# A change to a kernel

A Trainium2 kernel in raw Bass. Each change is traced through the code before it is run; then its result is given, and at the end why.

## The inputs

From the reference program:

~~~python
kernel_name = 'mk_audio_tower_d1_tok_audfeat4096_r4_b67b80'
~~~

The reference program's inputs, by name, type and shape:

~~~text
x: float32 [32, 256, 256]
L0_tok_W_proj: float32 [1024, 1024]
L0_tok_b_proj: float32 [1024]
L0_tok_ln_g: float32 [1024]
L0_tok_ln_b: float32 [1024]
L0_tok_W_wgen: float32 [1024, 40]
L0_tok_b_wgen: float32 [40]
L0_tok_W_ff: float32 [1024, 1024]
L0_tok_b_ff: float32 [1024]
L0_attn_w_qkv: float32 [1536, 1024]
L0_attn_b_qkv: float32 [1536]
L0_attn_w_o: float32 [1024, 512]
L0_attn_b_o: float32 [1024]
L0_ffn_up: float32 [16, 64, 256]
L0_ffn_down: float32 [16, 256, 64]
L0_ffn_perm: int32 [1024]
~~~

## The kernel

This version passes the check below. Parts that the changes do not touch are left out, as marked.

~~~python
import concourse.bass as bass
from concourse import mybir
from contextlib import ExitStack
BATCH, FRAMES, CHANNELS, STRIDE = 32, 256, 256, 4
SEQ = FRAMES // STRIDE
D = CHANNELS * STRIDE
TOKENS = BATCH * SEQ
P = 128
KB = D // P
N = 512
CH = TOKENS // N
TILES = N // P
TAPS, CONV_HEADS = 5, 8
LOGITS = TAPS * CONV_HEADS
PART = 512
HEAD = 64
PAIRS = PART // P
FF_HEADS, FF_IN, FF_MID = 16, 64, 256
FFB = 2 * FF_MID // P
EPS = 1e-5
# ... lines 21 to 28 stand in the diff
    h0_s = nc.dram_tensor("h0_s", [CH, P, KB * N], F32, kind="Internal").ap()
    h1_s = nc.dram_tensor("h1_s", [CH, P, KB * N], F32, kind="Internal").ap()
    vals_s = nc.dram_tensor("vals_s", [CH, P, PAIRS * N], F32, kind="Internal").ap()
    h2_s = [nc.dram_tensor(f"h2_s{c}", [D, N], F32, kind="Internal").ap() for c in range(CH)]
    stat_s = nc.dram_tensor("stat_s", [2 * CH, 2, N], F32, kind="Internal").ap()
    band_s = nc.dram_tensor("band_s", [CH, UNITS * BAND], F32, kind="Internal").ap()
    ctx = ExitStack()
    with ctx:
        base = (nc.sbuf_base + 63) // 64 * 64
        def place(name, shape, dt, at):
            return nc.alloc_sbuf_tensor_at(name, shape, dt, offset=base + at)
        def sem(name):
            return ctx.enter_context(nc.semaphore(name))
        KIB = 1024
        R1, R2, CONST = 0, 64 * KIB, 128 * KIB
        STAGE = CONST + 7 * KIB
        LNT = STAGE + 8 * KIB
        E = LNT + 10 * KIB
# ... lines 47 to 49 left out
        negs = place("negs", [P, SEQ], F32, CONST + 1024)
        vec = place("vec", [P, VECS], F32, CONST + 1536)
        valid = place("valid", [P, TAPS], F32, CONST + 1984)
        eps = place("eps", [P, 1], F32, CONST + 2016)
        rows = place("rows", [P, KB], I32, CONST + 2048)
        masked = place("masked", [P, SEQ], U8, CONST + 2176)
        maskf = place("maskf", [P, SEQ], F32, LNT)
        wg = place("wg", [P, KB, 2, LOGITS], F32R, CONST + 2304)
        smax = place("smax", [P, 2, TILES], F32, CONST + 4992)
        ssum = place("ssum", [P, 2, TILES], F32, CONST + 5056)
        mx5 = place("mx5", [P, UNITS], F32, CONST + 5120)
        su5 = place("su5", [P, UNITS], F32, CONST + 5248)
        lg5 = place("lg5", [P, UNITS, TAPS], F32, CONST + 5376)
        wk5 = place("wk5", [P, UNITS, TAPS], F32, CONST + 6016)
        rstd4 = place("rstd4", [P, TILES], F32, CONST + 6656)
        stage = place("stage", [P, 4, N], F32, STAGE)
        wg_raw = place("wg_raw", [P, KB, LOGITS], F32, LNT + 6 * KIB)
        wgs = place("wgs", [P, KB, LOGITS], F32, LNT + 8 * KIB)
        c_bc = place("c_bc", [P, LOGITS], F32, CONST + 6688)
        ccol = place("ccol", [P, 1], F32, CONST + 6848)
        diagc = place("diagc", [P, LOGITS], F32, CONST + 6880)
        acc = place("acc", [P, N], F32, LNT)
        sq = place("sq", [P, 2, N], F32, LNT + 2 * KIB)
        vacc = place("vacc", [P, N], F32, LNT + 6 * KIB)
        rstd = place("rstd", [P, N], F32, LNT + 8 * KIB)
        wp_h = place("wp_h", [P, KB, D], F32R, R1)
        wp_l = place("wp_l", [P, KB, D], F32R, R1 + 32 * KIB)
        xa_h = place("xa_h", [P, KB, N], F32R, E)
# ... lines 78 to 87 stand in the diff
        db_next = place("db_next", [P, KB, N], F32, R1 + 16 * KIB)
        db = [db0, db_next, db_next, db_late]
# ... lines 90 to 97 stand in the diff
        mt = place("mt", [P, N], F32, E + 42 * KIB)
        rt = place("rt", [P, N], F32, E + 44 * KIB)
        res = place("res", [P, 2, N], F32, E + 46 * KIB)
        fo = [place(f"fo{i}", [P, N], F32, at)
              for i, at in enumerate((E + 50 * KIB, E + 52 * KIB, LNT + 2 * KIB, LNT + 4 * KIB))]
        sq0 = place("sq0", [P, 2, N], F32, E + 32 * KIB)
        dc = place("dc", [P, KB, N], F32, R1 + 16 * KIB)
        vv = place("vv", [P, TILES, PART], F32, R1)
        wk_h = place("wk_h", [P, KB, PART], F32R, R1 + 32 * KIB)
        wk_l = place("wk_l", [P, KB, PART], F32R, R1 + 48 * KIB)
        wv_h = place("wv_h", [P, KB, PART], F32R, R2)
        wv_l = place("wv_l", [P, KB, PART], F32R, R2 + 16 * KIB)
        wq_h = place("wq_h", [P, KB, PART], F32R, R2 + 32 * KIB)
        wq_l = place("wq_l", [P, KB, PART], F32R, R2 + 48 * KIB)
        xc_h = place("xc_h", [P, KB, N], F32R, E)
        xc_l = place("xc_l", [P, KB, N], F32R, E + 16 * KIB)
        qk = place("qk", [P, 2, N], F32, E + 32 * KIB)
        pr = place("pr", [P, 2, N // 2], F32, E + 40 * KIB)
        pt = place("pt", [P, 2, N // 2], F32, E + 44 * KIB)
        vo = place("vo", [P, N], F32, E + 52 * KIB)
        wo_h = place("wo_h", [P, PAIRS, D], F32R, R2)
        wo_l = place("wo_l", [P, PAIRS, D], F32R, R2 + 16 * KIB)
        vs_h = place("vs_h", [P, PAIRS, N], F32R, R1 + 16 * KIB)
        vs_l = place("vs_l", [P, PAIRS, N], F32R, R1 + 24 * KIB)
        vs = place("vs", [P, PAIRS, N], F32, E + 16 * KIB)
        vs0 = place("vs0", [P, PAIRS, N], F32, LNT)
        h2 = [place(f"h2_{i}", [P, KB, N], F32, E + 32 * i * KIB) for i in range(2)]
        up_f = place("up_f", [P, KB, FF_MID], F32, R1)
        dn_f = place("dn_f", [P, KB * FFB, FF_IN], F32, R1 + 32 * KIB)
        gt = [place(f"gt{i}", [P, FFB, N], F32, at) for i, at in enumerate((R2, R1 + 40 * KIB))]
        hg = place("hg", [P, 2 * KB, N], F32, R2 + 16 * KIB)
        dd = place("dd", [P, KB, N], F32, R2 + 48 * KIB)
        mtd = [place(f"mtd{i}", [P, N], F32, at) for i, at in enumerate((E + 48 * KIB, R2 + 8 * KIB))]
        rtd = [place(f"rtd{i}", [P, N], F32, at) for i, at in enumerate((E + 50 * KIB, R2 + 10 * KIB))]
        bank = [ctx.enter_context(nc.psum_tensor(f"bank{i}", [P, N], F32)) for i in range(8)]
# ... lines 133 to 141 left out
        zero_ok, band_zeroed = sem("zero_ok"), [sem(f"band_zeroed{c}") for c in range(CH)]
        a_ld = [sem(f"a_ld{k}") for k in range(KB)]
        a_hi, a_lo, a_used, a_mm, a_ev = (sem(s) for s in ("a_hi", "a_lo", "a_used", "a_mm", "a_ev"))
# ... lines 145 to 151 left out
        sm5, exp5, skewed = (sem(s) for s in ("sm5", "exp5", "skewed"))
        band_ld = [[sem(f"band_ld{n}{i}") for i in range(2)] for n in range(2)]
        yt_mm, at_mm, yt_ev, ar_ev = (
            sem(s) for s in ("yt_mm", "at_mm", "yt_ev", "ar_ev"))
        cv_mm, cv_hi, cv_lo, ff_mm, ff_ev, ff_add = (
            sem(s) for s in ("cv_mm", "cv_hi", "cv_lo", "ff_mm", "ff_ev", "ff_add"))
# ... lines 158 to 176 left out
        def since(e, s, c, per, k):
            if isinstance(c, int):
                if c * per + k > 0:
                    e.wait_ge(s, c * per + k)
            else:
                e.wait_ge(s, c * per + k)
# ... lines 183 to 190 left out
        def weight_units():
            units = []
            for half in range(2):
                for k in range(KB):
                    cols = slice(half * N, half * N + N)
                    units.append((w_proj[k * P:(k + 1) * P, cols], wp_h[:, k, cols], wp_l[:, k, cols], "v"))
            for half in range(2):
                for k in range(KB):
                    cols = slice(half * N, half * N + N)
                    units.append((w_ff[k * P:(k + 1) * P, cols], wf_h[:, k, cols], wf_l[:, k, cols], "g"))
            for k in range(KB):
                units.append((w_qkv_t[k * P:(k + 1) * P, 2 * PART:3 * PART], wv_h[:, k, :], wv_l[:, k, :], "v"))
            for k in range(KB):
                for col, h, l, who in ((0, wq_h, wq_l, "g" if k < 4 else "v"), (1, wk_h, wk_l, "v")):
                    units.append((w_qkv_t[k * P:(k + 1) * P, col * PART:(col + 1) * PART],
                                  h[:, k, :], l[:, k, :], who))
            for half in range(2):
                for k in range(PAIRS):
                    cols = slice(half * N, half * N + N)
                    units.append((w_o_t[k * P:(k + 1) * P, cols], wo_h[:, k, cols], wo_l[:, k, cols], "g"))
            return units
# ... lines 212 to 217 stand in the diff
            if lo_before[1][upto]:
                e.wait_ge(w_lo_g, lo_before[1][upto])
        def unit_load(e, u):
            if u >= 4:
                who = 0 if units[u - 4][3] == "v" else 1
                e.wait_ge((w_lo_v, w_lo_g)[who], lo_before[who][u - 3])
            src = units[u][0]
            e.dma_start(stage[:, u % 4, :], src).then_inc(stage_ld[u % 4], 16)
        def slot_count(u):
            return 16 * (u // 4 + 1)
        def unit_views(u):
            return stage[:, u % 4, :], units[u][1], units[u][2]
        def unit_hi(act, u):
            act.wait_ge(stage_ld[u % 4], slot_count(u))
            st, h, _ = unit_views(u)
            act.activation(h, st, ACT.Copy).then_inc(w_hi, 1)
        def unit_lo(e, u):
# ... lines 235 to 237 left out
            e.tensor_tensor(l, st, h.bitcast(F32), ALU.subtract)\
# ... lines 239 to 253 left out
        def ln_center_dve(v, L, k, src, dst):
            if k == 0:
                since(v, ln_mean, L, 1, 1)
            v.tensor_tensor(dst, src, bank[LN_BANK][:, :], ALU.subtract).then_inc(ln_d, 1)
# ... lines 258 to 290 left out
        def stat_copy_act(act, L, S):
# ... lines 292 to 294 left out
            act.activation(mean_t[:, :], bank[LN_BANK][:, :], ACT.Copy).then_inc(st_copied, 1)
        def stat_center(e, L, S, k, src):
# ... lines 297 to 300 left out
            e.tensor_tensor(sq[:, k % 2, :], src, mean_t[:, :], ALU.subtract).then_inc(ln_d, 1)
# ... lines 302 to 307 left out
        def stat_var_pe(pe, L, S, b=LN_BANK):
            since(pe, ln_pool, L, 14, 14)
            since(pe, st_copied, S, 1, 1)
            for t in range(TILES):
                if L < CH:
                    tokens = vacc[:, t * P:(t + 1) * P]
                else:
                    tokens = vacc[:, :].rearrange("q (p t) -> q t p", t=TILES)[:, t, :]
                mm = pe.matmul(bank[b][:, t:t + 1], tokens, mean_w[:, 0:1],
                               start=True, stop=True)
            mm.then_inc(ln_var, 1)
        def stat_std_act(act, L, b=LN_BANK):
# ... lines 320 to 323 left out
            act.activation(rstd4[:, :], bank[b][:, 0:TILES], ACT.Sqrt, bias=eps[:, 0:1]).then_inc(ln_std, 1)
        def stat_recip_dve(v, L):
            since(v, ln_std, L, 1, 1)
            v.reciprocal(rstd4[:, :], rstd4[:, :]).then_inc(ln_rstd, 1)
        block = ctx.enter_context(nc.Block())
        @block.sync
        def _(sp):
            for k in range(KB):
                unit_load(sp, U_PROJ + k)
                sp.dma_start(xs[:, k, :], x_t[k * P:(k + 1) * P, 0:N]).then_inc(a_ld[k], 16)
                if k == 3:
                    sp.dma_start(vec[:, :], vecs).then_inc(const_ld, 16)
                    sp.dma_start(rows[:, :], perm).then_inc(const_ld, 16)
            for k in range(KB):
# ... lines 338 to 347 stand in the diff
            def a_load(c):
                for k in range(KB):
                    sp.wait_ge(a_lo, (c - 1) * KB + k + 1)
                    sp.dma_start(xs[:, k, :], x_t[k * P:(k + 1) * P, c * N:(c + 1) * N]).then_inc(a_ld[k], 16)
            def stat_store(S, i):
                if i == 0:
                    sp.wait_ge(st_copied, S + 1)
                    sp.dma_start(stat_s[S, 0:1, :], mean_t[0:1, :]).then_inc(mean_st, 16)
                else:
                    sp.wait_ge(ln_rstd, S + 1 if S < CH - 1 else S + CH + 2)
                    if S < CH - 1:
                        sp.dma_start(stat_s[S, 1].rearrange("(t p) -> p t", p=P), rstd4[:, :],
                                     allow_slow_non_contiguous=True).then_inc(rstd_st, 16)
                    else:
                        sp.dma_start(stat_s[S, 1].rearrange("(p t) -> p t", t=TILES), rstd4[:, :]).then_inc(rstd_st, 16)
            def a_store(c, g):
                sp.wait_ge(a_ev, c * KB + 4 * g + 4)
                sp.dma_start(h0_s[c, :, g * 4 * N:(g + 1) * 4 * N],
                             ho[:, 4 * g:4 * g + 4, :]).then_inc(a_st[g], 16)
            def b_load(n):
                for g in range(2):
                    sp.wait_ge(a_st[g], 16 * (n + 1))
                if n in (1, 3):
                    sp.wait_ge(a_mm, CH * KB)
                elif n == 2:
                    sp.wait_ge(yt_mm, KB * n)
                sp.dma_start(db[n][:, :, :], h0_s[n]).then_inc(b_ld[n], 16)
                if n < CH - 1:
                    sp.wait_ge(mean_st, 16 * (n + 1))
                    sp.wait_ge(rstd_st, 16 * (n + 1))
                    if n > 0:
                        sp.wait_ge(y_scaled, KB * n)
                    sp.dma_start(mt[:, :], stat_s[n, 0].partition_broadcast(P)).then_inc(b_ld[n], 16)
# ... lines 381 to 405 stand in the diff
                    band_zero(c + 1)
                if c == CH - 1:
                    b_load(0)
                if c > 0:
                    stat_store(c - 1, 0)
                    stat_store(c - 1, 1)
                    band_skew(c - 1)
                if c == CH - 1:
                    band_load(0)
                a_store(c, 0)
                a_store(c, 1)
            b_load(1)
            band_load(1)
# ... lines 419 to 461 left out
            def vs_load(c):
                if c == 0:
                    sp.wait_ge(xc_sc, 8 * CH)
                elif c == 1:
# ... lines 466 to 470 left out
            def h2_load(c):
                if c == 0:
                    sp.wait_ge(qk_mm, 8 * CH)
                elif c == 1:
# ... lines 475 to 482 left out
            def vo_store(c, m):
                sp.wait_ge(vo_ev, 8 * c + 2 * m + 2)
                sp.dma_start(vals_s[c, :, m * N:(m + 1) * N], vo[:, :]).then_inc(vo_st, 16)
# ... lines 486 to 501 left out
            for i in range(4):
                heads = slice(i * FF_HEADS // 4, (i + 1) * FF_HEADS // 4)
# ... lines 504 to 540 left out
        def _(g):
# ... lines 542 to 546 left out
            for s in range(P // SEQ):
                part = slice(s * SEQ, (s + 1) * SEQ)
                g.wait_ge(masks_ok, 8 + 2 * s)
                g.affine_select(out=valid[part, :], in_=valid[part, :], compare_op=ALU.is_ge, fill=0.0,
                                base=1 - TAPS, pattern=[[1, TAPS]], channel_multiplier=1).then_inc(masks_ok, 1)
                g.wait_ge(masks_ok, 9 + 2 * s)
                g.affine_select(out=maskf[part, :], in_=maskf[part, :], compare_op=ALU.is_gt, fill=0.0,
                                base=0, pattern=[[1, SEQ]], channel_multiplier=-1).then_inc(masks_ok, 1)
            g.wait_ge(masks_ok, 12)
            g.tensor_copy(masked[:, :], maskf[:, :]).then_inc(masks_ok, 1)
            for part in range(2):
                g.wait_ge(masks_ok, 13 + part)
                g.affine_select(out=fold[:, :], in_=fold[:, :], compare_op=ALU.not_equal, fill=1.0,
                                base=-part * LOGITS, pattern=[[-1, LOGITS]], channel_multiplier=1).then_inc(masks_ok, 1)
            g.memset(zero[:, :], 0.0).then_inc(zero_ok, 1)
            def a_sum(c, ks):
                for k in ks:
                    since(g, a_ev, c, 8, k + 1)
# ... lines 565 to 572 left out
            def b_add(c, m):
                since(g, ff_ev, c, 8, m + 1)
# ... lines 575 to 610 left out
            def gather(n, ks=range(KB)):
                for half in range(2):
                    g.wait_ge(o_st[n % 2][half], 16 * (n // 2 + 1))
# ... lines 614 to 648 left out
        def _(act):
            act.dma_start(wg_raw[:, :, :], w_gen.rearrange("(k p) n -> p k n", p=P)).then_inc(wg_ok, 16)
            def a_high(c, k):
                since(act, a_ld[k], c, 16, 16)
                released(act, c - 1, k, KB, a_used, a_mm)
                act.activation(xa_h[:, k, :], xs[:, k, :], ACT.Copy).then_inc(a_hi, 1)
# ... lines 655 to 659 left out
            def a_evac(c, ms):
                for m in ms:
# ... lines 662 to 664 left out
                        act.wait_ge(yr_lo, 8 * (c - 1) + m + 1)
                    act.wait_ge(a_mm, 8 * c + m + 1)
                    act.activation(ho[:, m, :], bank[m][:, :], ACT.Identity,
                                   bias=vec[:, B_PROJ + m:B_PROJ + m + 1]).then_inc(a_ev, 1)
            def y_high(n, k, src):
                since(act, yr_used, n, 8, k - 1)
                act.activation(yr_h[:, k % 2, :], src[:, k, :], ACT.Copy).then_inc(yr_hi, 1)
            def gate_logits(n):
                since(act, yr_used, n, 8, 8)
                since(act, lgt_mm, n - 1, 1, 1)
                act.activation(lg[:, :], bank[7][0:2 * LOGITS, :], ACT.Copy).then_inc(lg_ev, 1)
            def gate_exp(n):
                since(act, sm5, n, 8, 4)
                act.activation(lg5[:, :, :], lg5[:, :, :], ACT.Exp).then_inc(exp5, 1)
# ... lines 679 to 688 stand in the diff
                act.activation(fo[m % 4][:, :], bank[m][:, :], ACT.Relu,
                               bias=vec[:, B_FF + m:B_FF + m + 1]).then_inc(ff_ev, 1)
            def y_base(n, k):
                since(act, y_scaled, n, 8, k + 1)
                act.activation(db[n][:, k, :], db[n][:, k, :], ACT.Identity,
                               bias=vec[:, LN_B + k:LN_B + k + 1]).then_inc(y_b, 1)
            def y_late(k):
                act.wait_ge(yr_lo, 8 * (CH - 1) + k + 1)
                act.activation(db_late[:, k, :], db_late[:, k, :], ACT.Identity, scale=vec[:, LN_G + k:LN_G + k + 1],
                               bias=vec[:, LN_B + k:LN_B + k + 1]).then_inc(y_b, 1)
            def a_stats(n):
                y_high(n, 0, ho)
                y_high(n, 1, ho)
                y_high(n, 2, ho)
# ... lines 703 to 707 left out
            def a_step(c):
# ... lines 709 to 711 left out
                if c == 0:
                    act.wait_ge(wg_cent, 2)
                    act.activation(wg[:, :, 0, :], wgs[:, :, :], ACT.Copy).then_inc(wg_hi, 1)
# ... lines 715 to 751 left out
            def xc_high(n, k):
                since(act, xc_sc, n, 8, k + 1)
                released(act, n - 1, k, KB, xc_used, qk_mm)
                act.activation(xc_h[:, k, :], dc[:, k, :], ACT.Copy).then_inc(xc_hi, 1)
# ... lines 756 to 803 left out
            def c_softmax_exp(c, m):
                for j in range(2):
                    since(act, s_sub, c, 8, 2 * m + j + 1)
                    act.activation(pr[:, j, :], pr[:, j, :], ACT.Exp).then_inc(s_exp, 1)
            def c_qk(c, m):
                since(act, qk_mm, c, 8, 2 * m + 1)
                since(act, s_mm, c, 8, 2 * m)
                act.activation(qk[:, 0, :], bank[0][:, :], ACT.Identity,
                               bias=vec[:, B_Q + m:B_Q + m + 1]).then_inc(q_ev, 1)
            def c_pt(c, m, b=PT_BANK):
                since(act, pt_mm, c, PAIRS, m + 1)
                since(act, pv_mm, c, PAIRS, m)
                act.activation(pt[:, :, :], bank[b][:, :].rearrange("p (j n) -> p j n", j=2), ACT.Copy).then_inc(pt_ev, 1)
            def c_vals(c, m, banks=PV_BANK):
# ... lines 818 to 824 stand in the diff
                unit_hi(act, u)
            def c_values(c, ts):
                for t in ts:
                    since(act, v_mm, c, 4, t + 1)
                    since(act, pv_mm, c - 1, PAIRS, PAIRS)
                    act.activation(vv[:, t, :], bank[t][:, :], ACT.Copy).then_inc(v_ev, 1)
            def vs_high(c, ks):
                for k in ks:
                    since(act, vs_ld, c, 16, 16)
                    released(act, c - 1, k, PAIRS, vs_used, o_mm)
                    src = vs0 if c == 0 else vs
                    act.activation(vs_h[:, k, :], src[:, k, :], ACT.Copy).then_inc(vs_hi, 1)
            c_values(0, range(TILES))
            for u in range(U_V + 16, U_O):
                unit_hi(act, u)
            c_qk(0, 0)
            def c_step(c, ahead):
                later = not (isinstance(c, int) and c == 0)
                c_softmax_exp(c, 0)
                if later:
                    c_vals(c - 1, PAIRS - 1)
                    c_values(c, range(TILES))
# ... lines 847 to 911 left out
        def _(v):
            def a_low(c, k):
                since(v, a_hi, c, 8, k + 1)
                v.tensor_tensor(xa_l[:, k, :], xs[:, k, :], xa_h[:, k, :].bitcast(F32),
                                ALU.subtract).then_inc(a_lo, 1)
# ... lines 917 to 930 left out
            v.tensor_tensor(wgs[:, :, :], wgs[:, :, :], bank[7][:, 0:LOGITS].unsqueeze(1).to_broadcast([P, KB, LOGITS]),
                            ALU.subtract).then_inc(wg_cent, 1)
# ... lines 933 to 937 left out
            v.tensor_tensor(wg[:, :, 1, :], wgs[:, :, :], wg[:, :, 0, :].bitcast(F32), ALU.subtract).then_inc(wg_lo, 1)
# ... lines 939 to 941 left out
            def y_center(n, k):
                if k == 0:
                    v.wait_ge(b_ld[n], 48)
                v.tensor_tensor(db[n][:, k, :], db[n][:, k, :], mt[:, :], ALU.subtract).then_inc(y_cent, 1)
            def y_scale(n, k):
                since(v, y_cent, n, 8, k + 1)
                v.scalar_tensor_tensor(out=db[n][:, k, :], in0=db[n][:, k, :], scalar=vec[:, LN_G + k:LN_G + k + 1],
                                       in1=rt[:, :], op0=ALU.mult, op1=ALU.mult).then_inc(y_scaled, 1)
            def y_prep(n):
                y_center(n, 0)
                for k in range(KB):
                    if k + 1 < KB:
                        y_center(n, k + 1)
                    y_scale(n, k)
            def y_low(n, k, src):
                since(v, yr_hi, n, 8, k + 1)
                since(v, yr_used, n, 8, k - 1)
                v.tensor_tensor(yr_l[:, k % 2, :], src[:, k, :], yr_h[:, k % 2, :].bitcast(F32),
# ... lines 960 to 966 stand in the diff
                if n < CH - 1:
                    v.wait_ge(ln_rstd, n + 1)
                    v.tensor_tensor(tiled, turned, rstd4[:, :].unsqueeze(2).unsqueeze(3)
                                    .to_broadcast([P, TILES, CONV_HEADS, TAPS]), ALU.mult).then_inc(sm5, 1)
                else:
                    v.tensor_copy(tiled, turned).then_inc(sm5, 1)
                since(v, sm5, n, 8, 1)
                v.wait_ge(wg_lo, 2)
                v.tensor_tensor(tiled, tiled, c_bc[:, :].rearrange("p (h k) -> p h k", k=TAPS).unsqueeze(1)
                                .to_broadcast([P, TILES, CONV_HEADS, TAPS]), ALU.add).then_inc(sm5, 1)
                since(v, sm5, n, 8, 2)
                v.tensor_reduce(mx5[:, :], lg5[:, :, :], AX.X, ALU.max).then_inc(sm5, 1)
                since(v, sm5, n, 8, 3)
                v.tensor_tensor(lg5[:, :, :], lg5[:, :, :], mx5[:, :].unsqueeze(2).to_broadcast(per),
                                ALU.subtract).then_inc(sm5, 1)
# ... lines 982 to 985 left out
                v.tensor_tensor(wk5[:, :, :], lg5[:, :, :], valid[:, :].unsqueeze(1).to_broadcast(per),
                                ALU.mult).then_inc(sm5, 1)
                since(v, sm5, n, 8, 7)
                v.tensor_tensor(wk5[:, :, :], wk5[:, :, :], su5[:, :].unsqueeze(2).to_broadcast(per),
# ... lines 990 to 993 left out
                for k in range(KB):
                    stat_center(v, n, n, k, ho[:, k, :])
                    if k + 3 < KB:
                        y_low(n, k + 3, ho)
                stat_recip_dve(v, n)
                gates(n)
            for c in range(CH):
                if c > 0:
                    a_stats(c - 1)
                if c + 1 < CH:
                    for k in range(KB):
                        a_low(c + 1, k)
            y_prep(0)
# ... lines 1007 to 1017 stand in the diff
                if h > 0:
                    conv_low(0, h - 1)
            def late_sum():
                v.wait_ge(b_ld[CH - 1], 16)
                for k in range(1, KB):
                    if k > 1:
                        v.wait_ge(ln_pool, 14 * (CH - 1) + k - 1)
                    v.tensor_tensor(acc[:, :], db_late[:, 0, :] if k == 1 else acc[:, :], db_late[:, k, :],
                                    ALU.add).then_inc(ln_pool, 1)
            def b_step(c):
                if c == 0:
                    y_prep(1)
                    late_sum()
# ... lines 1031 to 1057 left out
            def xc_low(n, k):
                since(v, xc_hi, n, 8, k + 1)
                since(v, xc_sc, n, 8, k + 1)
                v.tensor_tensor(xc_l[:, k, :], dc[:, k, :], xc_h[:, k, :].bitcast(F32),
                                ALU.subtract).then_inc(xc_lo, 1)
# ... lines 1063 to 1067 left out
            def c_softmax_in(c, m):
                for j in range(2):
                    i = 2 * m + j + 1
                    view = bank[4 + j][:, 0:N // 2].rearrange("p (t n) -> p t n", t=TILES)
                    since(v, s_mm, c, 8, i)
                    v.memset(smax[:, j, :], 0.0)
                    v.copy_predicated(view, masked[:, :].unsqueeze(1).to_broadcast([P, TILES, SEQ]),
                                      negs[:, :].unsqueeze(1).to_broadcast([P, TILES, SEQ])).then_inc(s_masked, 1)
# ... lines 1076 to 1079 left out
                    v.tensor_tensor(pr[:, j, :].rearrange("p (t n) -> p t n", t=TILES), view,
                                    smax[:, j, :].unsqueeze(2).to_broadcast([P, TILES, SEQ]),
                                    ALU.subtract).then_inc(s_sub, 1)
            def c_softmax_out(c, m):
                for j in range(2):
                    i = 2 * m + j + 1
                    view = pr[:, j, :].rearrange("p (t n) -> p t n", t=TILES)
# ... lines 1087 to 1091 left out
                    v.tensor_tensor(view, view, ssum[:, j, :].unsqueeze(2).to_broadcast([P, TILES, SEQ]),
# ... lines 1093 to 1104 left out
            def o_low(c, ks):
                for k in ks:
                    since(v, vs_hi, c, 4, k + 1)
                    src = vs0 if c == 0 else vs
                    v.tensor_tensor(vs_l[:, k, :], src[:, k, :], vs_h[:, k, :].bitcast(F32),
                                    ALU.subtract).then_inc(vs_lo, 1)
# ... lines 1111 to 1152 left out
            def d_prep(n, ks):
                for k in ks:
# ... lines 1155 to 1158 left out
                    v.tensor_tensor(dd[:, k, :], hg[:, hg_block(n) + k, :], mtd[n % 2][:, :],
                                    ALU.subtract).then_inc(d_cent, 1)
# ... lines 1161 to 1182 left out
            def d_add(c, a):
                v.wait_ge(g_used, 32 * c + 4 * a + 4)
                dst = hg[:, hg_block(c) + a, :]
                v.tensor_tensor(dst, bank[4 + a % 2][:, :], dst, ALU.add).then_inc(d_ev, 1)
# ... lines 1187 to 1202 left out
        def _(pe):
            def a_group(c, g, k):
                ms = A_GROUPS[g]
                if k == 0:
                    since(pe, a_ev, c - 1, 8, ms[-1] + 1)
# ... lines 1208 to 1214 left out
                for m in ms:
                    cols = slice(m * P, (m + 1) * P)
                    mm = split3(pe, bank[m][:, :], (wp_h[:, k, cols], wp_l[:, k, cols]),
                                (xa_h[:, k, :], xa_l[:, k, :]), k == 0, k == KB - 1)
                    if k == KB - 1:
                        mm.then_inc(a_mm, 1)
                if g == 2 and k < KB - 1:
                    mm.then_inc(a_used, 1)
            def gate_weights():
# ... lines 1224 to 1227 left out
                for k in range(KB):
                    mm = pe.matmul(bank[7][0:LOGITS, 64:65], wg_raw[:, k, :], vec[:, LN_B + k:LN_B + k + 1],
                                   start=k == 0, stop=k == KB - 1)
                mm.then_inc(wg_mm, 1)
# ... lines 1232 to 1235 left out
            def a_step(c):
                for g in range(3):
                    for k in range(KB):
# ... lines 1239 to 1249 left out
                        if (g, k) == (0, 2):
                            pe.wait_ge(a_ev, 8 * c)
# ... lines 1252 to 1256 left out
            def gate_block(n, k):
                since(pe, yr_lo, n, 8, k + 1)
                if k == 0 and n < CH - 1:
                    pe.wait_ge(a_ev, 8 * (n + 1))
                if k == 0 and n == CH - 1:
                    pe.wait_ge(ff_ev, 8)
                for whole in (True, False) if k == 0 else (False, True):
                    if whole:
                        mm = pe.matmul(bank[7][0:2 * LOGITS, :], wg[:, k, :, :], yr_h[:, k % 2, :],
                                       start=k == 0, stop=k == KB - 1)
                    else:
                        mm = pe.matmul(bank[7][0:LOGITS, :], wg[:, k, 0, :], yr_l[:, k % 2, :],
                                       start=False, stop=False)
                mm.then_inc(yr_used, 1)
            def gate_turn(n):
                since(pe, lg_ev, n, 1, 1)
                for t in range(TILES):
                    mm = pe.matmul(bank[7][:, t * LOGITS:(t + 1) * LOGITS],
                                   lg[:, t * P:(t + 1) * P], fold[0:2 * LOGITS, :], start=True, stop=True)
                mm.then_inc(lgt_mm, 1)
# ... lines 1277 to 1313 stand in the diff
                if g == 0:
                    since(pe, cv_lo, c, 8, k + 1)
                if isinstance(c, int) and c == 0 and g < 2:
                    wait_units(pe, U_FF + KB * g + k + 1)
                for m in ms:
                    cols = slice(m * P, (m + 1) * P)
                    mm = split3(pe, bank[m][:, :], (wf_h[:, k, cols], wf_l[:, k, cols]),
                                (cv_h[:, k, :], cv_l[:, k, :]), k == 0, k == KB - 1)
                    if k == KB - 1:
                        mm.then_inc(ff_mm, 1)
            def b_step(c, ahead):
                LATE = CH - 1
                for i in range(2 * KB):
                    if c == 0 and i == 12:
                        ln_mean_pe(pe, LATE)
                    if c == 1 and i == 1:
                        pe.wait_ge(ff_ev, 8)
                        ln_var_pe(pe, LATE)
                    if not ahead and i == 1:
                        pe.wait_ge(ff_ev, 8 * (CH - 1))
# ... lines 1334 to 1345 left out
                elif c == 1:
                    pe.wait_ge(ln_std, CH)
                    pe.wait_ge(sm5, 8 * LATE + 1)
                elif ahead:
                    pe.wait_ge(ff_ev, 8 * c)
# ... lines 1351 to 1368 left out
            def c_values(c, ts, beside=None):
                if isinstance(c, int) and c == 0:
                    pe.wait_ge(ff_ev, 8 * CH)
                elif 2 in ts:
# ... lines 1373 to 1377 left out
                for k in range(KB):
# ... lines 1379 to 1383 left out
                    for t in ts:
                        cols = slice(t * P, (t + 1) * P)
                        mm = split3(pe, bank[t][:, :], (xc_h[:, k, cols], xc_l[:, k, cols]),
                                    (wv_h[:, k, :], wv_l[:, k, :]), k == 0, k == KB - 1)
                        if k == KB - 1:
                            mm.then_inc(v_mm, 1)
            def c_qk(c, m, beside=None):
# ... lines 1391 to 1393 left out
                elif m == 0:
                    since(pe, q_ev, c - 1, 4, 4)
                    since(pe, k_ev, c - 1, 4, 4)
                cols = slice(m * P, (m + 1) * P)
                for k in range(KB):
# ... lines 1399 to 1402 left out
                    for i, (wh, wl) in enumerate(((wq_h, wq_l), (wk_h, wk_l))):
                        mm = split3(pe, bank[i][:, :], (wh[:, k, cols], wl[:, k, cols]),
                                    (xc_h[:, k, :], xc_l[:, k, :]), k == 0, k == KB - 1)
                        if k == KB - 1:
                            mm.then_inc(qk_mm, 1)
                    if m == PAIRS - 1 and k < KB - 1:
                        mm.then_inc(xc_used, 1)
                    if beside and k == 3:
                        beside()
            def c_scores(c, m):
# ... lines 1413 to 1415 left out
                halves = [slice(HEAD * j, HEAD * j + HEAD) for j in range(2)]
                for u in range(TILES // 2):
                    for s in range(2):
                        for i in range(2):
                            at = (2 * u + i) * P + s * SEQ
                            for j in range(2):
                                mm = pe.matmul(bank[4 + j][halves[i], u * P + s * SEQ:u * P + (s + 1) * SEQ],
                                               qk[halves[j], 0, at:at + SEQ], qk[halves[j], 1, at:at + SEQ],
                                               start=True, stop=True)
                                if (u, s, i) == (1, 1, 1):
                                    mm.then_inc(s_mm, 1)
            def c_turn(c, m, b=PT_BANK):
                for j in range(2):
# ... lines 1429 to 1433 left out
                    for u in range(TILES // 2):
                        at = j * N // 2 + u * P
                        mm = pe.transpose(bank[b][:, at:at + P], pr[:, j, u * P:(u + 1) * P], ident[:, :])
                mm.then_inc(pt_mm, 1)
            def c_mix(c, m, banks=PV_BANK):
# ... lines 1439 to 1441 left out
                halves = [slice(HEAD * j, HEAD * j + HEAD) for j in range(2)]
                for t in range(TILES):
                    for j in range(2):
                        col = m * P + j * HEAD
                        for s in range(2):
                            mm = pe.matmul(bank[banks[s]][halves[j], t * SEQ:(t + 1) * SEQ],
                                           vv[halves[s], t, col:col + HEAD], pt[halves[s], j, t * SEQ:(t + 1) * SEQ],
                                           start=True, stop=True)
                mm.then_inc(pv_mm, 1)
# ... lines 1451 to 1473 left out
            c_values(0, range(TILES))
# ... lines 1475 to 1477 left out
            def o_group(c, g, k):
# ... lines 1479 to 1489 left out
                for m in ms:
                    cols = slice(m * P, (m + 1) * P)
                    mm = split3(pe, bank[m][:, :], (wo_h[:, k, cols], wo_l[:, k, cols]),
                                (vs_h[:, k, :], vs_l[:, k, :]), k == 0, k == PAIRS - 1)
                    if k == PAIRS - 1:
                        mm.then_inc(o_mm, 1)
                if g == 2 and k < PAIRS - 1:
                    mm.then_inc(vs_used, 1)
# ... lines 1498 to 1519 left out
            def ff_up(c, a, blk):
# ... lines 1521 to 1523 left out
                cols = slice(blk * P, (blk + 1) * P)
                halves = [slice(FF_IN * j, FF_IN * (j + 1)) for j in range(2)]
                for j, r in enumerate(halves):
                    mm = pe.matmul(bank[2 * blk + j][:, :], up_f[r, a, cols], dd[r, a, :], start=True, stop=True)
                mm.then_inc(up_mm, 2)
            def ff_down(c, a, i):
# ... lines 1530 to 1532 left out
                side = slice(FF_IN * head, FF_IN * (head + 1))
# ... lines 1534 to 1539 left out
            for blk in range(2):
                if blk == VAR_BANK // 2:
                    pe.wait_ge(ln_std, 3 * CH - 1)
                ff_up(0, 0, blk)
            pe.wait_ge(o_ev, 8 * CH)
            for s in range(CH * KB):
                c, a = divmod(s, KB)
                if s + 1 < CH * KB:
                    for blk in range(2):
                        ff_up((s + 1) // KB, (s + 1) % KB, blk)
                for i in range(FFB):
                    ff_down(c, a, i)
                if s == 1:
                    stat_mean_pe(pe, 3 * CH - 1)
# ... lines 1554 to 1566 stand in the diff
    import numpy as np
    import concourse.bacc as bacc
    from concourse.bass_utils import run_bass_kernel_spmd
    a = {k: np.asarray(v) for k, v in inputs.items()}
    def cols(v):
        return v.reshape(-1, P).T
    arrays = {
        "x_t": a["x"].reshape(TOKENS, D).T,
        "w_proj": a["L0_tok_W_proj"],
        "w_ff": a["L0_tok_W_ff"],
        "w_gen": a["L0_tok_W_wgen"],
        "w_qkv_t": a["L0_attn_w_qkv"].T,
        "w_o_t": a["L0_attn_w_o"].T,
        "up": a["L0_ffn_up"],
        "down": a["L0_ffn_down"],
        "vecs": np.concatenate([cols(a["L0_tok_b_proj"]), cols(a["L0_tok_ln_g"]), cols(a["L0_tok_ln_b"]),
                                cols(a["L0_tok_b_ff"]), cols(a["L0_attn_b_o"]), cols(a["L0_attn_b_qkv"]),
                                cols(np.pad(a["L0_tok_b_wgen"], (0, P - LOGITS)))], axis=1),
        "perm": cols(a["L0_ffn_perm"]),
# ... lines 1586 to 1597 left out
    return np.ascontiguousarray(got).reshape(BATCH, SEQ, D)
~~~

## The check

Each version is built for the chip and then run in the instruction-level simulator with its race detector on. The run must end, and the outputs must be finite and agree with the reference within bounds. A version can fail by a data race, a semaphore race, a deadlock, NaN or inf, wrong values, a read of memory that it has not written, or a refusal by the build. The simulator fills memory that was never written with NaN and refuses most reads of bytes that still belong to an earlier tile.

## Change 1, to the kernel above

~~~diff
--- before.py
+++ after.py
@@ -21,8 +21,9 @@
 MASKED = -10000.0
 B_PROJ, LN_G, LN_B, B_FF, B_O, B_Q, B_K, B_V, B_GEN = 0, 8, 16, 24, 32, 40, 44, 48, 52
 VECS = 53
-BAND = P * (P + 1)
 UNITS = TILES * CONV_HEADS
+ROW = P + TAPS - 1
+BAND = SEQ * (ROW + 1) + SEQ
 def audio_tower(nc, x_t, w_proj, w_ff, w_gen, w_qkv_t, w_o_t, up, down, vecs, perm, *outs):
     F32, F32R, I32, U8 = mybir.dt.float32, mybir.dt.float32r, mybir.dt.int32, mybir.dt.uint8
     ALU, ACT, AX = mybir.AluOpType, mybir.ActivationFunctionType, mybir.AxisListType
@@ -78,10 +79,10 @@
         xa_l = place("xa_l", [P, KB, N], F32R, E + 16 * KIB)
         xs = place("xs", [P, KB, N], F32, R2)
         ho = place("ho", [P, KB, N], F32, R2 + 16 * KIB)
-        zero = place("zero", [P, UNITS * BAND // P // 2], F32, R2 + 48 * KIB)
+        zero = place("zero", [P, UNITS * BAND // P], F32, R2 + 48 * KIB)
         mean_t = place("mean_t", [P, N], F32, E + 52 * KIB)
         db0 = place("db0", [P, KB, N], F32, R2 + 32 * KIB)
-        band0 = place("band0", [P, UNITS, P], F32, R2 + 48 * KIB)
+        band0 = place("band0", [P, UNITS // 2, P], F32, R2 + 48 * KIB)
         wf_h = place("wf_h", [P, KB, D], F32R, R2)
         wf_l = place("wf_l", [P, KB, D], F32R, R2 + 32 * KIB)
         db_late = place("db_late", [P, KB, N], F32, R1)
@@ -90,8 +91,8 @@
         cv_h = place("cv_h", [P, KB, N], F32R, R1 + 32 * KIB)
         cv_l = place("cv_l", [P, KB, N], F32R, R1 + 48 * KIB)
         yt = place("yt", [P, 2, N], F32, E)
-        ar = place("ar", [P, 2, N], F32, E + 8 * KIB)
-        band = place("band", [P, UNITS, P], F32, E + 16 * KIB)
+        ar = place("ar", [P, 2, N // 2], F32, E + 8 * KIB)
+        band = place("band", [P, UNITS // 2, P], F32, E + 16 * KIB)
         yr_h = place("yr_h", [P, 2, N], F32R, E + 32 * KIB)
         yr_l = place("yr_l", [P, 2, N], F32R, E + 36 * KIB)
         lg = place("lg", [2 * LOGITS, N], F32, E + 40 * KIB)
@@ -212,6 +213,10 @@
         units = weight_units()
         U_PROJ, U_FF, U_V, U_QK, U_O, U_END = 0, 16, 32, 40, 56, 64
         lo_before = [[sum(1 for u in units[:n] if u[3] == who) for n in range(len(units) + 1)] for who in "vg"]
+        def one_seq(x, s):
+            return x.rearrange("p (t s q) -> p s t q", s=2, q=SEQ)[:, s]
+        def cv_out(h, s):
+            return bank[CV_BANK + h % 2 * 2 + s][:, 0:N // 2].rearrange("p (t q) -> p t q", q=SEQ)
         def wait_units(e, upto):
             if lo_before[0][upto]:
                 e.wait_ge(w_lo_v, lo_before[0][upto])
@@ -338,10 +343,7 @@
                 unit_load(sp, U_PROJ + KB + k)
             def band_zero(c):
                 sp.wait_ge(zero_ok, 1)
-                half = UNITS * BAND // 2
-                for i in range(2):
-                    sp.dma_start(band_s[c, i * half:(i + 1) * half].rearrange("(p n) -> p n", p=P),
-                                 zero[:, :]).then_inc(band_zeroed[c], 16)
+                sp.dma_start(band_s[c].rearrange("(p n) -> p n", p=P), zero[:, :]).then_inc(band_zeroed[c], 16)
             band_zero(0)
             for u in range(U_FF, U_FF + 4):
                 unit_load(sp, u)
@@ -381,25 +383,28 @@
                     sp.dma_start(rt[:, :], stat_s[n, 1].partition_broadcast(P)).then_inc(b_ld[n], 16)
             def band_skew(n):
                 sp.wait_ge(sm5, n * 8 + 8)
-                sp.wait_ge(band_zeroed[n], 32)
-                dst = band_s[n].rearrange("(u n) -> u n", u=UNITS)[:, 0:P * (P + 1)]
-                dst = dst.rearrange("u (t n) -> t u n", t=P)[:, :, 0:TAPS]
-                sp.dma_start(dst, wk5[:, :, :]).then_inc(skewed, 16)
+                sp.wait_ge(band_zeroed[n], 16)
+                for s in range(2):
+                    dst = band_s[n].rearrange("(u n) -> u n", u=UNITS)[:, s * SEQ:s * SEQ + SEQ * (ROW + 1)]
+                    dst = dst.rearrange("u (q n) -> q u n", q=SEQ)[:, :, 0:TAPS]
+                    sp.dma_start(dst, wk5[s * SEQ:(s + 1) * SEQ, :, :]).then_inc(skewed, 16)
             def band_load(n):
-                sp.wait_ge(skewed, 16 * (n + 1))
+                sp.wait_ge(skewed, 32 * (n + 1))
                 if n == 0:
                     for c in range(CH):
-                        sp.wait_ge(band_zeroed[c], 32)
+                        sp.wait_ge(band_zeroed[c], 16)
                 elif n == 1:
                     sp.wait_ge(a_mm, CH * KB)
                 else:
                     sp.wait_ge(at_mm, n * KB)
-                src = band_s[n].rearrange("(u n) -> u n", u=UNITS)[:, TAPS - 1:TAPS - 1 + P * P]
-                src = src.rearrange("u (p n) -> p u n", p=P)
+                src = band_s[n].rearrange("(u n) -> u n", u=UNITS)[:, TAPS - 1:TAPS - 1 + SEQ * ROW]
+                src = src.rearrange("(m a) (q n) -> a q m n", a=2, q=SEQ)[:, :, :, 0:P]
                 dst = band0 if n == 0 else band
                 for i in range(2):
-                    part = slice(i * UNITS // 2, (i + 1) * UNITS // 2)
-                    sp.dma_start(dst[:, part, :], src[:, part, :]).then_inc(band_ld[n % 2][i], 16)
+                    part = slice(i * UNITS // 4, (i + 1) * UNITS // 4)
+                    for a in range(2):
+                        sp.dma_start(dst[a * SEQ:(a + 1) * SEQ, part, :], src[a][:, part, :])\
+                          .then_inc(band_ld[n % 2][i], 16)
             for c in range(CH):
                 if c + 1 < CH:
                     a_load(c + 1)
@@ -679,10 +684,11 @@
             def turn_evac(n, h):
                 since(act, yt_mm, n, 8, h + 1)
                 since(act, cv_mm, n, 8, h - 1)
-                act.activation(yt[:, h % 2, :], bank[YT_BANK + h % 2][:, :], ACT.Copy).then_inc(yt_ev, 1)
+                act.activation(yt[:, h % 2, :], bank[yt_bank(n, h)][:, :], ACT.Copy).then_inc(yt_ev, 1)
             def conv_high(n, h):
                 since(act, cv_mm, n, 8, h + 1)
-                act.activation(cv_h[:, h, :], bank[CV_BANK + h % 2][:, :], ACT.Copy).then_inc(cv_hi, 1)
+                for s in range(2):
+                    act.activation(one_seq(cv_h[:, h, :], s), cv_out(h, s), ACT.Copy).then_inc(cv_hi, 1)
             def ff_relu(c, m):
                 since(act, ff_mm, c, 8, m + 1)
                 since(act, fo_st[m % 4], c, 32, 16 * (m // 4))
@@ -818,7 +824,7 @@
                 since(act, pv_mm, c, PAIRS, m + 1)
                 since(act, vo_st, c, 64, 16 * m)
                 for s in range(2):
-                    act.activation(vo[:, :].rearrange("p (t s q) -> p s t q", s=2, q=SEQ)[:, s],
+                    act.activation(one_seq(vo[:, :], s),
                                    bank[banks[s]][:, 0:N // 2].rearrange("p (t q) -> p t q", q=SEQ), ACT.Identity,
                                    bias=vec[:, B_V + m:B_V + m + 1]).then_inc(vo_ev, 1)
             for u in range(U_V, U_V + 16):
@@ -960,7 +966,7 @@
                                 ALU.subtract).then_inc(yr_lo, 1)
             def gates(n):
                 since(v, lgt_mm, n, 1, 1)
-                since(v, skewed, n - 1, 16, 16)
+                since(v, skewed, n - 1, 32, 32)
                 per = [P, UNITS, TAPS]
                 tiled = lg5[:, :, :].rearrange("p (h t) k -> p t h k", t=TILES)
                 turned = bank[7][:, 0:TILES * LOGITS].rearrange("p (t h k) -> p t h k", t=TILES, h=CONV_HEADS)
@@ -1007,11 +1013,13 @@
             def band_evac(n, h):
                 since(v, at_mm, n, 8, h + 1)
                 since(v, cv_mm, n, 8, h - 1)
-                v.tensor_copy(ar[:, h % 2, :], bank[AT_BANK + h % 2][:, :]).then_inc(ar_ev, 1)
+                v.tensor_copy(ar[:, h % 2, :], bank[at_bank(n, h)][:, 0:N // 2]).then_inc(ar_ev, 1)
             def conv_low(n, h):
-                since(v, cv_hi, n, 8, h + 1)
-                v.tensor_tensor(cv_l[:, h, :], bank[CV_BANK + h % 2][:, :],
-                                cv_h[:, h, :].bitcast(F32), ALU.subtract).then_inc(cv_lo, 1)
+                for s in range(2):
+                    v.wait_ge(cv_hi, 16 * n + 2 * h + s + 1)
+                    ins = v.tensor_tensor(one_seq(cv_l[:, h, :], s), cv_out(h, s),
+                                          one_seq(cv_h[:, h, :].bitcast(F32), s), ALU.subtract)
+                ins.then_inc(cv_lo, 1)
             for h in range(CONV_HEADS + 1):
                 if h < CONV_HEADS:
                     band_evac(0, h)
@@ -1277,37 +1285,44 @@
             def turn(n, h):
                 if h == 0:
                     pe.wait_ge(y_b, 8 * n + 8)
-                if h < 2:
-                    if n == 0:
-                        pe.wait_ge(a_ev, 8 * CH)
-                    else:
-                        pe.wait_ge(ff_ev, 8 * (n - 1) + 3 + h)
-                else:
-                    pe.wait_ge(yt_ev, 8 * n + h - 1)
+                if h == 0 and n == 0:
+                    pe.wait_ge(a_ev, 8 * CH)
+                elif h == 0:
+                    pe.wait_ge(ff_ev, 8 * (n - 1) + AT_BANKS[0] + 1)
+                elif n > 0:
+                    pe.wait_ge(yt_ev, 8 * n + h)
+                elif h > 1:
+                    pe.wait_ge(yt_ev, h - 1)
                 y, b = db[n], band0 if n == 0 else band
                 for t in range(TILES):
-                    mm = pe.transpose(bank[YT_BANK + h % 2][:, t * P:(t + 1) * P], y[:, h, t * P:(t + 1) * P],
+                    mm = pe.transpose(bank[yt_bank(n, h)][:, t * P:(t + 1) * P], y[:, h, t * P:(t + 1) * P],
                                       ident[:, :])
                 mm.then_inc(yt_mm, 1)
                 if h % 4 == 0:
-                    pe.wait_ge(band_ld[n % 2][h // 4], 16 * (n // 2 + 1))
-                if h >= 2:
-                    since(pe, ar_ev, n, 8, h - 1)
-                for t in range(TILES):
-                    mm = pe.transpose(bank[AT_BANK + h % 2][:, t * P:(t + 1) * P], b[:, h * TILES + t, :],
+                    pe.wait_ge(band_ld[n % 2][h // 4], 32 * (n // 2 + 1))
+                if n > 0 and h > 0:
+                    pe.wait_ge(ar_ev, 8 * n + h)
+                elif h > 1:
+                    pe.wait_ge(ar_ev, h - 1)
+                for u in range(TILES // 2):
+                    mm = pe.transpose(bank[at_bank(n, h)][:, u * P:(u + 1) * P], b[:, h * TILES // 2 + u, :],
                                       ident[:, :])
                 mm.then_inc(at_mm, 1)
             def conv(n, h):
                 if h < 2:
-                    since(pe, ff_ev, n - 1, 8, 5 + h)
+                    since(pe, ff_ev, n - 1, 8, CV_BANK + 2 * h + 2)
                 if h >= 2:
                     since(pe, cv_lo, n, 8, h - 1)
                 since(pe, yt_ev, n, 8, h + 1)
                 since(pe, ar_ev, n, 8, h + 1)
+                halves = [slice(SEQ * i, SEQ * i + SEQ) for i in range(2)]
                 for t in range(TILES):
-                    cols = slice(t * P, (t + 1) * P)
-                    mm = pe.matmul(bank[CV_BANK + h % 2][:, cols], yt[:, h % 2, cols], ar[:, h % 2, cols],
-                                   start=True, stop=True)
+                    for f in range(2):
+                        col = t * P + f * SEQ
+                        for s in range(2):
+                            mm = pe.matmul(bank[CV_BANK + h % 2 * 2 + s][halves[f], t * SEQ:(t + 1) * SEQ],
+                                           yt[halves[s], h % 2, col:col + SEQ],
+                                           ar[halves[s], h % 2, t * SEQ:(t + 1) * SEQ], start=True, stop=True)
                 mm.then_inc(cv_mm, 1)
             def ff_group(c, g, k):
                 ms = A_GROUPS[g]
@@ -1554,13 +1569,17 @@
                 if s == STAT_FROM + KB - 1:
                     stat_var_pe(pe, 3 * CH - 1, 2 * CH - 2)
 A_GROUPS = [(0, 1, 2), (3, 4, 5), (6, 7)]
-YT_BANK, AT_BANK, CV_BANK = 0, 2, 4
+YT_BANKS, AT_BANKS, CV_BANK = (0, 6), (1, 7), 2
 PT_BANK, PT_LAST = 2, 6
 PV_BANK, PV_LAST = (7, 3), (7, 0)
 SUM_SPLIT = 5
 VAR_BANK = 3
 LAST_PREP = {0: (4, 5), 1: (6, 7)}
 PREP_AFTER, STAT_FROM, GATHER_AFTER = 3, 5, 4
+def yt_bank(n, h):
+    return YT_BANKS[h % 2 if n == 0 else 0]
+def at_bank(n, h):
+    return AT_BANKS[h % 2 if n == 0 else 0]
 def hg_block(n):
     return (n + 1) % 2 * KB
 def kernel(**inputs):
~~~

### Trace

1. Hunks in order.
   - `BAND`/`ROW`: ROW = 132, BAND = 64·133+64 = 8576.
   - `zero`, `band0`, `ar`, `band`: new sizes.
   - Helpers `one_seq` and `cv_out`.
   - `band_zero`: one DMA, so `band_zeroed` reaches 16.
   - `band_skew`/`band_load`: two skew DMAs (`skewed` 32 per chunk) and two loads per half (`band_ld` 32).
   - `turn_evac`: bank through `yt_bank`. `conv_high`: two activations, so `cv_hi` gains 16 per chunk.
   - `c_vals`: uses `one_seq`.
   - `gates`: `skewed` wait of 32.
   - `band_evac`/`conv_low`: new banks, halves and `cv_hi` counts.
   - `turn`/`conv`: new waits, banks and 64×64 matmuls.
   - Constants: YT (0,6), AT (1,7), CV_BANK from 4 to 2.

2. Space. `zero` is 32·8576/128 = 2144 floats, 8576 bytes from R2+48 KiB, clear of `db0`, which ends at R2+48 KiB. `band0` is 16·128·4 = 8 KiB over `zero`, and `band_load(0)` waits `band_zeroed[c], 16` for all four chunks. One DMA per chunk now gives 16. `ar` is 2 KiB and `band` 8 KiB, both smaller than before. These sizes fit.

3. Does the skew address the right cells? The write goes to unit offset s·64 + q·133 + k. The load row q starts at 4 + q·132, so the column is s·64 + q + k − 4. For s=0, q=0 the columns are −4..0. A negative column of row q>0 falls into columns 128..131 of row q−1, which `[:, :, :, 0:P]` drops; row 0 falls in bytes before offset 4. For s=1, q=0 the columns are 60..64, and the first four carry zeros through `valid`. Row 63 has columns 59..63 and 123..127. The two skew DMAs never name the same cell. The last write is 64+63·133+4 = 8447 and the last read 4+63·132+127 = 8447, both below 8576. Slices end at 8576 and 8452, which is legal. Addresses agree.

4. Unit layout. `tiled` uses unit h·4+t. `(m a)` with a=2 gives a = t%2 and m = 2h + t//2. `b[:, h * TILES // 2 + u, :]` is 2h+u. The transposed column is u·128 + a·64 + q = t·64+q, and the partition is s·64+j. `conv` multiplies `yt[halves[s], .., t*128+f*64..]` by `ar[halves[s], .., t*64..]`, giving channel half f by token q of sequence s. `cv_out` and `one_seq` put it at t·128+s·64+q. The values are right.

5. Array tiles. Row tile s=0 writes bank CV and s=1 writes bank CV+1. The Trainium skill's PSUM page says different row tiles must not write one bank at once; here they do not. Column halves f share a bank, but in different quadrants. Each product is complete with start=True, so cleared bits lose nothing.

6. Semaphore counts. `skewed`: 32(n+1) in `band_load` and 32n in `gates`; n=0 needs nothing, n=3 waits 96. `band_ld[n%2][i]`: 32 for n=0,1 and 64 for n=2,3. `cv_hi` for n=1, h=3, s=1 is waited at 16+6+1+1 = 24, which is the 24th increment. Whether an omitted line also waits on `cv_hi` cannot be seen; the printed `ff_group` waits on `cv_lo`.

7. ACT against DVE on conv banks. `conv_low` half s waits until the activation of half s is counted. ACT may then read bank CV+1 while DVE reads CV, which are different banks. DVE has one PSUM input and one SBUF input. `cv_lo` sits on the second instruction of a FIFO engine. No conflict appears.

8. Turn banks for n=0. h=0 waits `a_ev` 32, so banks 0, 1, 6, 7 have been evacuated by the last projection chunk. h=2 reuses 0 and 1 after `yt_ev`≥1 and `ar_ev`≥1; h=7 reuses 6 and 7 after 6. For n=1, h=0 waits `ff_ev` 2, which frees banks 0 and 1; h=3 waits `yt_ev` 11 and `ar_ev` 11, so the prior head was copied. `turn_evac(n,h-1)` needs only conv h−3, so no cycle shows.

9. Conv banks at chunk start. n=1, h=0 waits `ff_ev` 4 and writes 2, 3 (m=2,3 copied). h=1 waits 6 and writes 4, 5. h=2 waits `cv_lo` 9, i.e. head 0 done. Even heads use 2, 3 and odd heads 4, 5. Entry is guarded.

10. Conv banks at chunk end: who takes them next? `ff_group(c, 0, k)` has `ms` = (0, 1, 2), so bank 2 is a conv bank now. Its complete wait is `since(pe, cv_lo, c, 8, k + 1)`, plus weight waits for c=0. At k=0 in chunk 0 that is `cv_lo`≥1, only head 0. The k=0 step writes banks 0, 1 and then 2 with start=True. Bank 2 last held head 6 (6%2·2+0+2 = 2).

11. Is head 6's reading ordered before that by something else? The latest conv is `conv(0, 7)`, which waits `cv_lo`≥6 (heads 0 to 5), `yt_ev`≥8 and `ar_ev`≥8. The DVE loop runs `band_evac(0, h)` and then `conv_low(0, h-1)`, so `ar_ev`=8 comes from `band_evac(0,7)`, before `conv_low(0,6)`. So `ar_ev` proves conv_low up to head 5 only. The ACT side of `conv_high(0,6)` is not implied either. `cv_lo`≥7 is first demanded at k=6, far after the k=0 write to bank 2.

12. Was this safe before? The old groups met YT 0,1 and AT 2,3, whose last copies were covered by `conv(0,7)`'s `yt_ev` and `ar_ev` waits. Old CV banks 4,5 belong to group 1, which runs after group 0's k=7 wait of `cv_lo` 8. Moving CV to 2..5 puts bank 2 into group 0 without a matching wait. Banks 3, 4 and 5 stay in group 1 and remain covered.

13. Could omitted lines close it? `b_step`'s omitted lines 1334-1345 and 1351-1368 are unseen. The printed `ff_group` is complete and its k-by-k `cv_lo` wait is only useful if it starts before all heads are ready. No printed line supplies `cv_lo`≥7. The access repeats at the start of each chunk's group 0.

14. Consequence. PE's first write to bank 2 is unordered with DVE's `cv_out(6, 0)` read and perhaps ACT's. The PSUM page demands a semaphore guard by bank and quadrant. If timing actually lost, head 6 of one sequence would be wrong, but the detector reports the missing order first. Nothing earlier in the run was found faulty: layout, counts and sizes hold. Forecast: a data race on PSUM bank 2 between the feed-forward matmul at k=0 and the conv evacuation of head 6. The remaining doubt is a wait in an omitted line.

Verdict before the run: it fails with a data race (chance of passing: 16 in 100).

### Result

The version failed with a data race.

~~~text
PsumBankConflict: PSUM bank conflict (core 0): PE WRITE(bank2) and the earlier Activation READ(bank2) both use PSUM bank 2, partitions 0-31, and nothing orders them: the earlier instruction is Activation instruction #175 and engine PE is only synchronized with Activation instructions through #174.
Prior Instruction I-2064 : ACT Activation wait:S[cv_mm]>=7 out=[dt.float32r@cv_h_91_set+3072:[[4096, 128], [128, 4], [1, 64]]] in=[dt.float32@bank2_set:[[512, 128], [1, 256]], 0, 1, 0] func=ActivationFunctionType.Copy  update:S[cv_hi]++1
Current Instruction I-6522 :  PE Matmult out=[dt.float32@bank2_set:[[512, 128], [1, 512]]] in=[dt.float32r@cv_h_91_set:[[4096, 128], [1, 512]], dt.float32r@wf_h_87_set+256:[[8192, 128], [1, 128]]] start_tensor_calc=True stop_tensor_calc=False tile_size=(128, 128) tile_position=(0, 0) 
~~~

## Trying a fix

Steps 10 and 11 found this: the earlier access is ACT's bank-2 read at `cv_mm` 7, `conv_high(0, 6)` with `s` = 0; PE's write is `ff_group(0, 0, 0)`, set off by `CV_BANK` 2. `cv_lo` 7 in each chunk covers ACT and DVE.

~~~diff
--- before.py
+++ after.py
@@ -1328,5 +1328,5 @@
                 ms = A_GROUPS[g]
                 if g == 0:
-                    since(pe, cv_lo, c, 8, k + 1)
+                    since(pe, cv_lo, c, 8, max(k + 1, 7))
                 if isinstance(c, int) and c == 0 and g < 2:
                     wait_units(pe, U_FF + KB * g + k + 1)
~~~

`cv_lo` 8c+7 follows both `conv_low` halves of head 6, and each follows its `cv_hi`, so bank 2 is free in every chunk; k = 7 still waits for head 8c+8. Head 6's conv and head 7's turn must already precede group 0 on PE, because they use its banks, so a deadlock is unlikely. The remaining risk is a second fault in later chunks, where the order of the steps is left out. Chance of passing: 83 in 100.

The patched version passed the check.

The run confirms that the patch cures the fault in the simulator; it was not run on a chip. At k = 0 it also holds banks 0 and 1, which need no such wait, so group 0 can no longer start while head 6's reads finish. The earlier heads are not all newly waited for: `conv(0, 6)`, which fills bank 2, already waits for `cv_lo` ≥ 5. "head 8c+8" should read count 8c+8. "because they use its banks" is false for chunk 0: head 7's turn uses banks 6 and 7. Other conv banks lie in group 1, already covered.

## Why change 1 failed

The rule comes from the Trainium skill's PSUM page: two engines on one bank and quadrant at once collide, and the chip does not stall them. So the first write to a bank needs a wait that covers its last readers. Before the change, conv used banks 4 and 5, in group 1, which follows group 0's `cv_lo` ≥ 8 at k=7. After it, head 6 uses bank 2, which group 0 writes at k=0 behind its own `cv_lo` ≥ 1 and `conv(0, 7)`'s `cv_lo` ≥ 6 only. A chip could also overwrite head 6 before it is read (not run).

The trace in hindsight. The forecast was right. Steps 10 and 11 decided it. Step 14 puts DVE's read first and adds "perhaps ACT's"; the message names the ACT read, and DVE's later read of the same view is likewise uncovered by the printed waits.

One detail of step 14 is false: bank 2 holds half s=0 of all four tiles, so an early overwrite would damage head 6 of four sequences, not one. The forecast does not rest on it. Step 13 left open a wait in omitted lines; the result settles that nothing ordered the pair. The addressing and counts of steps 3, 4 and 6 recount correctly, and the patched version keeps them. The repeat in later chunks, step 13, was not seen: the check stopped at the first chunk's pair, and the patched wait covers all chunks.

To carry over. When a change moves a stage to other PSUM banks, find the next writer of each new bank and check that it is ordered, directly or through other waits, after the last reads of that bank by every engine. A series of waits with rising counts protects a bank only if the bank's first write comes after the wait whose count covers those reads.
